# Packing the in-unit field pairs four to a duo with 64x64 matmuls, and the shorter round plan that results

A Trainium2 kernel in raw Bass, reviewed for correctness before it was run.

## The reference

~~~python
import numpy as np
import jax
import jax.numpy as jnp
def _softmax(x, axis=-1):
    return jax.nn.softmax(x, axis=axis)
def _gelu(x):
    return jax.nn.gelu(x, approximate=True)
def _silu(x):
    return jax.nn.silu(x)
def _sigmoid(x):
    return jax.nn.sigmoid(x)
def _layernorm(x, axis=-1, eps=1e-05):
    m = jnp.mean(x, axis=axis, keepdims=True)
    v = jnp.var(x, axis=axis, keepdims=True)
    return (x - m) / jnp.sqrt(v + eps)
def _scatter_add(tgt, idx, src, axis=0):
    return tgt.at[idx].add(src)
def _segment_sum(src, seg, n):
    return jax.ops.segment_sum(src, seg, n)
kernel_name = 'mk_dlrm_tower_d1_rec_r8_2623c5'
def setup_inputs(seed: int=0):
    np.random.seed(seed)
    _w = jnp.asarray
    def _rec_inputs():
        import jax
        import jax.numpy as jnp
        _tk = jax.random.key(seed)
        dense_ctx = jax.random.normal(jax.random.fold_in(_tk, 190), (512, 16), jnp.float32)
        ids = jnp.stack([jax.random.randint(jax.random.fold_in(_tk, 200 + f), (512,), 0, v, jnp.int32) for f, v in enumerate([125000, 12500, 1000, 1000, 1000, 125000, 1250, 12500, 1250, 12500, 12500, 125000, 1000, 12500, 1250, 12500, 1250, 1000, 1250, 1250, 1250, 1250, 1250, 1250, 1000, 1250, 12500, 1000, 1000, 1000, 1250, 1250, 1000, 1000, 1000, 1000, 1000, 1000, 1250, 1250])], axis=1)
        tbl_0 = 0.05 * jax.random.normal(jax.random.fold_in(_tk, 500 + 0), (125000, 64), jnp.float32)
        tbl_1 = 0.05 * jax.random.normal(jax.random.fold_in(_tk, 500 + 1), (12500, 64), jnp.float32)
        tbl_2 = 0.05 * jax.random.normal(jax.random.fold_in(_tk, 500 + 2), (1000, 64), jnp.float32)
        tbl_3 = 0.05 * jax.random.normal(jax.random.fold_in(_tk, 500 + 3), (1000, 64), jnp.float32)
        tbl_4 = 0.05 * jax.random.normal(jax.random.fold_in(_tk, 500 + 4), (1000, 64), jnp.float32)
        tbl_5 = 0.05 * jax.random.normal(jax.random.fold_in(_tk, 500 + 5), (125000, 64), jnp.float32)
        tbl_6 = 0.05 * jax.random.normal(jax.random.fold_in(_tk, 500 + 6), (1250, 64), jnp.float32)
        tbl_7 = 0.05 * jax.random.normal(jax.random.fold_in(_tk, 500 + 7), (12500, 64), jnp.float32)
        tbl_8 = 0.05 * jax.random.normal(jax.random.fold_in(_tk, 500 + 8), (1250, 64), jnp.float32)
        tbl_9 = 0.05 * jax.random.normal(jax.random.fold_in(_tk, 500 + 9), (12500, 64), jnp.float32)
        tbl_10 = 0.05 * jax.random.normal(jax.random.fold_in(_tk, 500 + 10), (12500, 64), jnp.float32)
        tbl_11 = 0.05 * jax.random.normal(jax.random.fold_in(_tk, 500 + 11), (125000, 64), jnp.float32)
        tbl_12 = 0.05 * jax.random.normal(jax.random.fold_in(_tk, 500 + 12), (1000, 64), jnp.float32)
        tbl_13 = 0.05 * jax.random.normal(jax.random.fold_in(_tk, 500 + 13), (12500, 64), jnp.float32)
        tbl_14 = 0.05 * jax.random.normal(jax.random.fold_in(_tk, 500 + 14), (1250, 64), jnp.float32)
        tbl_15 = 0.05 * jax.random.normal(jax.random.fold_in(_tk, 500 + 15), (12500, 64), jnp.float32)
        tbl_16 = 0.05 * jax.random.normal(jax.random.fold_in(_tk, 500 + 16), (1250, 64), jnp.float32)
        tbl_17 = 0.05 * jax.random.normal(jax.random.fold_in(_tk, 500 + 17), (1000, 64), jnp.float32)
        tbl_18 = 0.05 * jax.random.normal(jax.random.fold_in(_tk, 500 + 18), (1250, 64), jnp.float32)
        tbl_19 = 0.05 * jax.random.normal(jax.random.fold_in(_tk, 500 + 19), (1250, 64), jnp.float32)
        tbl_20 = 0.05 * jax.random.normal(jax.random.fold_in(_tk, 500 + 20), (1250, 64), jnp.float32)
        tbl_21 = 0.05 * jax.random.normal(jax.random.fold_in(_tk, 500 + 21), (1250, 64), jnp.float32)
        tbl_22 = 0.05 * jax.random.normal(jax.random.fold_in(_tk, 500 + 22), (1250, 64), jnp.float32)
        tbl_23 = 0.05 * jax.random.normal(jax.random.fold_in(_tk, 500 + 23), (1250, 64), jnp.float32)
        tbl_24 = 0.05 * jax.random.normal(jax.random.fold_in(_tk, 500 + 24), (1000, 64), jnp.float32)
        tbl_25 = 0.05 * jax.random.normal(jax.random.fold_in(_tk, 500 + 25), (1250, 64), jnp.float32)
        tbl_26 = 0.05 * jax.random.normal(jax.random.fold_in(_tk, 500 + 26), (12500, 64), jnp.float32)
        tbl_27 = 0.05 * jax.random.normal(jax.random.fold_in(_tk, 500 + 27), (1000, 64), jnp.float32)
        tbl_28 = 0.05 * jax.random.normal(jax.random.fold_in(_tk, 500 + 28), (1000, 64), jnp.float32)
        tbl_29 = 0.05 * jax.random.normal(jax.random.fold_in(_tk, 500 + 29), (1000, 64), jnp.float32)
        tbl_30 = 0.05 * jax.random.normal(jax.random.fold_in(_tk, 500 + 30), (1250, 64), jnp.float32)
        tbl_31 = 0.05 * jax.random.normal(jax.random.fold_in(_tk, 500 + 31), (1250, 64), jnp.float32)
        tbl_32 = 0.05 * jax.random.normal(jax.random.fold_in(_tk, 500 + 32), (1000, 64), jnp.float32)
        tbl_33 = 0.05 * jax.random.normal(jax.random.fold_in(_tk, 500 + 33), (1000, 64), jnp.float32)
        tbl_34 = 0.05 * jax.random.normal(jax.random.fold_in(_tk, 500 + 34), (1000, 64), jnp.float32)
        tbl_35 = 0.05 * jax.random.normal(jax.random.fold_in(_tk, 500 + 35), (1000, 64), jnp.float32)
        tbl_36 = 0.05 * jax.random.normal(jax.random.fold_in(_tk, 500 + 36), (1000, 64), jnp.float32)
        tbl_37 = 0.05 * jax.random.normal(jax.random.fold_in(_tk, 500 + 37), (1000, 64), jnp.float32)
        tbl_38 = 0.05 * jax.random.normal(jax.random.fold_in(_tk, 500 + 38), (1250, 64), jnp.float32)
        tbl_39 = 0.05 * jax.random.normal(jax.random.fold_in(_tk, 500 + 39), (1250, 64), jnp.float32)
        _rk = jax.random.fold_in(_tk, 7)
        W_top1 = 0.0354441 * jax.random.normal(jax.random.fold_in(_tk, 801), (796, 512), jnp.float32)
        W_top2 = 0.0441942 * jax.random.normal(jax.random.fold_in(_tk, 802), (512, 256), jnp.float32)
        W_top3 = 0.0625 * jax.random.normal(jax.random.fold_in(_tk, 803), (256, 1), jnp.float32)
        b_top1 = jnp.zeros((512,), jnp.float32)
        b_top2 = jnp.zeros((256,), jnp.float32)
        return (dense_ctx, ids, tbl_0, tbl_1, tbl_2, tbl_3, tbl_4, tbl_5, tbl_6, tbl_7, tbl_8, tbl_9, tbl_10, tbl_11, tbl_12, tbl_13, tbl_14, tbl_15, tbl_16, tbl_17, tbl_18, tbl_19, tbl_20, tbl_21, tbl_22, tbl_23, tbl_24, tbl_25, tbl_26, tbl_27, tbl_28, tbl_29, tbl_30, tbl_31, tbl_32, tbl_33, tbl_34, tbl_35, tbl_36, tbl_37, tbl_38, tbl_39, W_top1, b_top1, W_top2, b_top2, W_top3)
    dense_ctx, ids, tbl_0, tbl_1, tbl_2, tbl_3, tbl_4, tbl_5, tbl_6, tbl_7, tbl_8, tbl_9, tbl_10, tbl_11, tbl_12, tbl_13, tbl_14, tbl_15, tbl_16, tbl_17, tbl_18, tbl_19, tbl_20, tbl_21, tbl_22, tbl_23, tbl_24, tbl_25, tbl_26, tbl_27, tbl_28, tbl_29, tbl_30, tbl_31, tbl_32, tbl_33, tbl_34, tbl_35, tbl_36, tbl_37, tbl_38, tbl_39, W_top1, b_top1, W_top2, b_top2, W_top3 = _rec_inputs()
    def _L0_rec_setup():
        import jax, jax.numpy as jnp
        import numpy as np
        def _pair_indices(num_fields):
            i_idx, j_idx = np.triu_indices(num_fields, k=1)
            return (jnp.asarray(i_idx), jnp.asarray(j_idx))
        key = jax.random.key(seed)
        k1, k2 = jax.random.split(key)
        B, F, D = (256, 40, 64)
        P = F * (F - 1) // 2
        x = jax.random.normal(k1, (B, F, D), dtype=jnp.float32)
        W = jax.random.normal(k2, (P, D, D), dtype=jnp.float32) * (1.0 / np.sqrt(D))
        return {'x': x, 'W': W}
    _L0_rec_all = _L0_rec_setup()
    _L0_rec_in = {k: v for k, v in _L0_rec_all.items() if k in ('W',)}
    del _L0_rec_all
    return {'dense_ctx': dense_ctx, 'ids': ids, 'tbl_0': tbl_0, 'tbl_1': tbl_1, 'tbl_2': tbl_2, 'tbl_3': tbl_3, 'tbl_4': tbl_4, 'tbl_5': tbl_5, 'tbl_6': tbl_6, 'tbl_7': tbl_7, 'tbl_8': tbl_8, 'tbl_9': tbl_9, 'tbl_10': tbl_10, 'tbl_11': tbl_11, 'tbl_12': tbl_12, 'tbl_13': tbl_13, 'tbl_14': tbl_14, 'tbl_15': tbl_15, 'tbl_16': tbl_16, 'tbl_17': tbl_17, 'tbl_18': tbl_18, 'tbl_19': tbl_19, 'tbl_20': tbl_20, 'tbl_21': tbl_21, 'tbl_22': tbl_22, 'tbl_23': tbl_23, 'tbl_24': tbl_24, 'tbl_25': tbl_25, 'tbl_26': tbl_26, 'tbl_27': tbl_27, 'tbl_28': tbl_28, 'tbl_29': tbl_29, 'tbl_30': tbl_30, 'tbl_31': tbl_31, 'tbl_32': tbl_32, 'tbl_33': tbl_33, 'tbl_34': tbl_34, 'tbl_35': tbl_35, 'tbl_36': tbl_36, 'tbl_37': tbl_37, 'tbl_38': tbl_38, 'tbl_39': tbl_39, 'W_top1': W_top1, 'b_top1': b_top1, 'W_top2': W_top2, 'b_top2': b_top2, 'W_top3': W_top3, 'L0_rec_W': _L0_rec_in['W']}
def reference(dense_ctx, ids, tbl_0, tbl_1, tbl_2, tbl_3, tbl_4, tbl_5, tbl_6, tbl_7, tbl_8, tbl_9, tbl_10, tbl_11, tbl_12, tbl_13, tbl_14, tbl_15, tbl_16, tbl_17, tbl_18, tbl_19, tbl_20, tbl_21, tbl_22, tbl_23, tbl_24, tbl_25, tbl_26, tbl_27, tbl_28, tbl_29, tbl_30, tbl_31, tbl_32, tbl_33, tbl_34, tbl_35, tbl_36, tbl_37, tbl_38, tbl_39, W_top1, b_top1, W_top2, b_top2, W_top3, L0_rec_W):
    import jax
    import jax.numpy as jnp
    def _L0_rec_ref(x, W):
        import jax, jax.numpy as jnp
        import numpy as np
        def _pair_indices(num_fields):
            i_idx, j_idx = np.triu_indices(num_fields, k=1)
            return (jnp.asarray(i_idx), jnp.asarray(j_idx))
        B, F, D = x.shape
        i_idx, j_idx = _pair_indices(F)
        vi = x[:, i_idx, :]
        vj = x[:, j_idx, :]
        viW = jnp.einsum('bpd,pde->bpe', vi, W)
        out = jnp.einsum('bpe,bpe->bp', viW, vj)
        return out
    e = jnp.stack([tbl_0[ids[:, 0]], tbl_1[ids[:, 1]], tbl_2[ids[:, 2]], tbl_3[ids[:, 3]], tbl_4[ids[:, 4]], tbl_5[ids[:, 5]], tbl_6[ids[:, 6]], tbl_7[ids[:, 7]], tbl_8[ids[:, 8]], tbl_9[ids[:, 9]], tbl_10[ids[:, 10]], tbl_11[ids[:, 11]], tbl_12[ids[:, 12]], tbl_13[ids[:, 13]], tbl_14[ids[:, 14]], tbl_15[ids[:, 15]], tbl_16[ids[:, 16]], tbl_17[ids[:, 17]], tbl_18[ids[:, 18]], tbl_19[ids[:, 19]], tbl_20[ids[:, 20]], tbl_21[ids[:, 21]], tbl_22[ids[:, 22]], tbl_23[ids[:, 23]], tbl_24[ids[:, 24]], tbl_25[ids[:, 25]], tbl_26[ids[:, 26]], tbl_27[ids[:, 27]], tbl_28[ids[:, 28]], tbl_29[ids[:, 29]], tbl_30[ids[:, 30]], tbl_31[ids[:, 31]], tbl_32[ids[:, 32]], tbl_33[ids[:, 33]], tbl_34[ids[:, 34]], tbl_35[ids[:, 35]], tbl_36[ids[:, 36]], tbl_37[ids[:, 37]], tbl_38[ids[:, 38]], tbl_39[ids[:, 39]]], axis=1)
    z = _L0_rec_ref(e, L0_rec_W)
    z = z.reshape(z.shape[0], -1)
    h = jnp.concatenate([z, dense_ctx], axis=1)
    h = jnp.maximum(h @ W_top1 + b_top1, 0.0)
    h = jnp.maximum(h @ W_top2 + b_top2, 0.0)
    y = h @ W_top3
    return y
_drawn_inputs = setup_inputs
def setup_inputs(seed=0):
    import zlib
    import numpy as np
    out = dict(_drawn_inputs(seed))
    spreads = {'b_top1': (0.0, 0.1), 'b_top2': (0.0, 0.1)}
    factors = {}
    for name, (base, spread) in spreads.items():
        noise = np.random.default_rng([zlib.crc32(name.encode()), seed]).standard_normal(out[name].shape)
        drawn = base * np.exp(spread * noise) if base else spread * noise
        out[name] = jnp.asarray(drawn.astype(out[name].dtype))
    for name, factor in factors.items():
        out[name] = (out[name] * factor).astype(out[name].dtype)
    return out
~~~

## The kernel before

This version passed the check below.

~~~python
from contextlib import ExitStack
import concourse.bass as bass
from concourse import mybir
F32 = mybir.dt.float32
I32 = mybir.dt.int32
ALU = mybir.AluOpType
ACT = mybir.ActivationFunctionType
ROWS = 128
BANK = 512
FIELDS = 40
DIM = 64
BATCH = 512
DENSE = 16
CHUNKS = BATCH // ROWS
UNITS = FIELDS // 2
QUAD = 32
ROUND = 4
DUO_SLOTS = 3
PROD_ROUNDS = 4
PROD_SLOTS = PROD_ROUNDS * ROUND
LAG = 2
GATHER_SLOTS = 4
W_SLOTS = 8
PAIRED = 12
QUADS = (UNITS - PAIRED) // 2
BLOCK_ROUNDS = QUAD // 4
DENSE_AT = 104
GATHERS_A_ROUND = 2
def pair_index(i, j):
    return i * FIELDS - i * (i + 1) // 2 + (j - i - 1)
HOT_FIELDS = [2, 3, 4, 12]
HOT_UNITS = len(HOT_FIELDS) // 2
LANES = 125
HOT_SLOTS = 3
FIELD_ORDER = HOT_FIELDS + [f for f in range(FIELDS) if f not in HOT_FIELDS]
def fields_of(u):
    return FIELD_ORDER[2 * u], FIELD_ORDER[2 * u + 1]
class Plan:
    def __init__(self):
        pairs = []
        for u in range(PAIRED):
            pairs += [("pair", k, u) for k in range(u)]
            if u % 2:
                pairs.append(("own", u - 1, u))
        assert len(pairs) % ROUND == 0
        self.rounds = [pairs[i:i + ROUND] for i in range(0, len(pairs), ROUND)]
        self.quad_start = []
        inside = []
        for c in range(QUADS):
            u = PAIRED + 2 * c
            self.quad_start.append(len(self.rounds))
            inside += [("pair", u, u + 1), ("own", u, u + 1)]
            if len(inside) == ROUND:
                self.rounds.append(inside)
                inside = []
            for k in range(0, u, 2):
                self.rounds.append([("low", k, c), ("low", k + 1, c), ("high", k, c), ("high", k + 1, c)])
        assert not inside
        self.duos = [d for r in self.rounds for d in r]
        self.blocks = -(-len(self.rounds) // BLOCK_ROUNDS)
        self.tail_rows = 4 * (len(self.rounds) - BLOCK_ROUNDS * (self.blocks - 1))
        self.first_shared = self.quad_start[1] - 2
        left = CHUNKS * 2 * (UNITS - PAIRED - 4)
        self.added = []
        for r in range(self.first_shared, len(self.rounds)):
            left -= GATHERS_A_ROUND
            if self.is_quad(r) and (left <= 0 or r % 2 == 0):
                self.added.append(r)
    def is_quad(self, r):
        return self.rounds[r][0][0] == "low"
    def first_round(self, u):
        if u >= PAIRED:
            return self.quad_start[(u - PAIRED) // 2]
        return next(d for d, duo in enumerate(self.duos) if u in duo[1:]) // ROUND
    def transposed_at(self, u):
        if u >= PAIRED:
            return ROUND * (self.first_round(u) - 2 + u % 2)
        return next(d for d, duo in enumerate(self.duos) if u in duo[1:])
    def tile_pairs(self, d, half):
        kind, k, c = self.duos[d]
        if kind == "own":
            a, b = fields_of(c if half else k)
            return ((b, a, slice(0, DIM)), None) if half else (None, (a, b, slice(0, DIM)))
        i = fields_of(k)[half]
        if kind == "pair":
            return tuple((i, j, slice(0, DIM)) for j in fields_of(c))
        part = slice(0, DIM // 2) if kind == "low" else slice(DIM // 2, DIM)
        u = PAIRED + 2 * c
        return tuple((i, j, part) for j in fields_of(u) + fields_of(u + 1))
    def place(self, d, half):
        r, n = divmod(d, ROUND)
        row = 4 * (r % BLOCK_ROUNDS)
        if not self.is_quad(r):
            row += 2 * (n // 2)
        return r // BLOCK_ROUNDS, 2 * (n % 2) + half, row
def dlrm_tower(nc, ids, hot_ids, lane_rows, tables, w1_in, w2_in, head_in, dense_in, w_in, identity, selector, out):
    plan = Plan()
    NBLK = plan.blocks
    H1 = w1_in.shape[2]
    H2 = w2_in.shape[2]
    M1, M2 = H1 // ROWS, H2 // ROWS
    TAIL_K = DENSE_AT + DENSE
    with ExitStack() as ctx:
        def sb(name, shape, dt=F32):
            return ctx.enter_context(nc.sbuf_tensor(name, shape, dt))
        def psum(name, shape):
            return ctx.enter_context(nc.psum_tensor(name, shape, F32))
        def sem(name):
            return ctx.enter_context(nc.semaphore(name))
        ids_sb = sb("ids_sb", [ROWS, CHUNKS, FIELDS], I32)
        ident = sb("ident", [ROWS, ROWS])
        select = sb("select", [ROWS, 2, 2 * QUAD])
        per_lane = lane_rows.shape[1]
        hot_ids_sb = sb("hot_ids_sb", [LANES, HOT_UNITS, 2, BATCH], I32)
        lane_rows_sb = sb("lane_rows_sb", [LANES, per_lane])
        hot_tables = sb("hot_tables", [LANES, HOT_UNITS, 2, per_lane * DIM])
        hot = sb("hot", [LANES, HOT_SLOTS, 2, BATCH])
        gathered = sb("gathered", [ROWS, GATHER_SLOTS, CHUNKS, 2 * DIM])
        x = sb("x", [ROWS, UNITS, BATCH])
        x_quad = sb("x_quad", [ROWS, 2 * QUADS, BATCH])
        w = sb("w", [ROWS, W_SLOTS, ROUND, ROWS])
        prod = sb("prod", [ROWS, PROD_SLOTS, 2, BATCH])
        zT = sb("zT", [ROWS, NBLK, BATCH])
        w1 = sb("w1", [ROWS, NBLK, H1])
        w2 = sb("w2", [ROWS, M1, H2])
        head = sb("head", [ROWS, M1 + 2 * M2])
        y_row = sb("y_row", [1, BATCH])
        h1 = [prod[:, m // 2, m % 2, :] for m in range(M1)]
        h2 = [prod[:, M1 // 2 + m // 2, m % 2, :] for m in range(M2)]
        b1, b2, w3 = head[:, 0:M1], head[:, M1:M1 + M2], head[:, M1 + M2:M1 + 2 * M2]
        y_ps = psum("y_ps", [ROWS, DUO_SLOTS, 2, BANK])
        z_ps = psum("z_ps", [ROWS, BANK])
        t_ps = psum("t_ps", [ROWS, BANK])
        h1_ps = [t_ps[:, :], y_ps[:, 0, 0, :], y_ps[:, 0, 1, :], y_ps[:, 1, 0, :]]
        h2_ps = [y_ps[:, 1, 1, :], y_ps[:, 2, 0, :]]
        out_ps = y_ps[0:1, 2, 1, :]
        assert M1 == len(h1_ps) and M2 == len(h2_ps)
        ids_loaded = sem("ids_loaded")
        ident_loaded = sem("ident_loaded")
        select_loaded = sem("select_loaded")
        head_loaded = sem("head_loaded")
        w1_loaded = sem("w1_loaded")
        dense_loaded = sem("dense_loaded")
        lane_rows_loaded = sem("lane_rows_loaded")
        hot_ids_loaded = [sem(f"hot_ids_loaded{u}") for u in range(HOT_UNITS)]
        hot_tables_loaded = [sem(f"hot_tables_loaded{u}") for u in range(HOT_UNITS)]
        hot_ready = sem("hot_ready")
        hot_used = sem("hot_used")
        w_loaded = [sem(f"w_loaded{s}") for s in range(W_SLOTS)]
        unit_gathered = [sem(f"unit_gathered{s}") for s in range(GATHER_SLOTS)]
        unit_transposed = sem("unit_transposed")
        x_ready = sem("x_ready")
        quad_ready = sem("quad_ready")
        y_ready = sem("y_ready")
        prod_ready = sem("prod_ready")
        added = sem("added")
        summed = sem("summed")
        z_saved = sem("z_saved")
        tail_saved = sem("tail_saved")
        h1_summed = sem("h1_summed")
        h1_ready = sem("h1_ready")
        h2_summed = sem("h2_summed")
        h2_ready = sem("h2_ready")
        out_summed = sem("out_summed")
        out_ready = sem("out_ready")
        out_stored = sem("out_stored")
        block = ctx.enter_context(nc.Block())
        @block.sync
        def _(sp):
            sp.dma_start(ids_sb[:, :, :], ids).then_inc(ids_loaded, 16)
            for u in range(HOT_UNITS):
                sp.dma_start(hot_ids_sb[:, u, :, :],
                             hot_ids[u:u + 1, :, :].broadcast_to([LANES, 2, BATCH])).then_inc(hot_ids_loaded[u], 16)
            sp.dma_start(ident[:, :], identity).then_inc(ident_loaded, 16)
            for r in range(len(plan.rounds)):
                slot = r % W_SLOTS
                if r == 2:
                    sp.wait_ge(x_ready, 1)
                if r >= W_SLOTS:
                    sp.wait_ge(y_ready, ROUND * (r - W_SLOTS + 1))
                sp.dma_start(w[:, slot, :, :], w_in[:, ROUND * r:ROUND * (r + 1), :]).then_inc(w_loaded[slot], 16)
            sp.wait_ge(out_ready, 1)
            sp.dma_start(out.rearrange("b o -> o b"), y_row[:, :]).then_inc(out_stored, 16)
            sp.wait_ge(out_stored, 16)
        @block.gpsimd
        def _(pool):
            pool.wait_ge(ids_loaded, 16)
            def gather(g):
                u, part = divmod(g, 2 * CHUNKS)
                s, c = divmod(part, CHUNKS)
                f = fields_of(u)[s]
                slot = u % GATHER_SLOTS
                if part == 0 and u > HOT_UNITS:
                    before = (u - 1 - HOT_UNITS) // GATHER_SLOTS + 1
                    pool.wait_ge(unit_gathered[(u - 1) % GATHER_SLOTS], 16 * 2 * CHUNKS * before)
                if part == 0 and u >= HOT_UNITS + GATHER_SLOTS:
                    pool.wait_ge(unit_transposed, u - HOT_UNITS - GATHER_SLOTS + 1)
                nc.gpsimd.indirect_dma_start(
                    gathered[:, slot, c, s * DIM:(s + 1) * DIM], None, tables[f][:, :],
                    bass.IndirectOffsetOnAxis(ap=ids_sb[:, c, f:f + 1], axis=0),
                ).then_inc(unit_gathered[slot], 16)
            gathers = 2 * CHUNKS * UNITS
            g = 2 * CHUNKS * HOT_UNITS
            while g < 2 * CHUNKS * (PAIRED + 4):
                gather(g)
                g += 1
            for r in range(plan.first_shared, len(plan.rounds)):
                for _ in range(GATHERS_A_ROUND):
                    if g < gathers:
                        gather(g)
                        g += 1
                if r in plan.added:
                    for n in range(2):
                        low = (ROUND * r + n) % PROD_SLOTS
                        high = low + 2
                        pool.wait_ge(prod_ready, ROUND * r + n + 3)
                        nc.gpsimd.tensor_tensor(prod[:, low, :, :], prod[:, low, :, :], prod[:, high, :, :],
                                                ALU.add).then_inc(added, 1)
        @block.scalar
        def _(act):
            act.dma_start(lane_rows_sb[:, :], lane_rows).then_inc(lane_rows_loaded, 16)
            for u in range(HOT_UNITS):
                for s, f in enumerate(fields_of(u)):
                    act.dma_start(hot_tables[:, u, s, :],
                                  tables[f].rearrange("(p q) e -> p (q e)", q=per_lane)).then_inc(
                                      hot_tables_loaded[u], 16)
            act.dma_start(select[:, :, :], selector).then_inc(select_loaded, 16)
            act.dma_start(head[:, :], head_in).then_inc(head_loaded, 16)
            act.dma_start(zT[DENSE_AT:TAIL_K, NBLK - 1, :], dense_in).then_inc(dense_loaded, 16)
            def save_x(u):
                if u < HOT_UNITS:
                    act.wait_ge(hot_used, per_lane * (u + 1))
                else:
                    act.wait_ge(unit_transposed, u - HOT_UNITS + 1)
                nc.scalar.copy(x[:, u, :], t_ps[:, :]).then_inc(x_ready, 1)
                if u >= PAIRED:
                    act.wait_ge(x_ready, u + 1)
                    for s in range(2):
                        for h in range(2):
                            n = 2 * (u % 2) + s
                            last = nc.scalar.copy(x_quad[n * QUAD:(n + 1) * QUAD, u - PAIRED - u % 2 + h, :],
                                                  x[s * DIM + h * QUAD:s * DIM + (h + 1) * QUAD, u, :])
                    last.then_inc(quad_ready, 1)
            def save_z(b):
                act.wait_ge(summed, BLOCK_ROUNDS * (b + 1))
                nc.scalar.copy(zT[:, b, :], z_ps[:, :]).then_inc(z_saved, 1)
            for r in range(len(plan.rounds)):
                for d in range(ROUND * r, ROUND * (r + 1)):
                    for u in range(UNITS):
                        if plan.transposed_at(u) == d:
                            save_x(u)
                if r == 12:
                    act.dma_start(w1[:, :, :], w1_in).then_inc(w1_loaded, 16)
                    act.dma_start(w2[:, :, :], w2_in).then_inc(w1_loaded, 16)
                if (r - LAG) % BLOCK_ROUNDS == BLOCK_ROUNDS - 1 and r >= LAG:
                    save_z((r - LAG) // BLOCK_ROUNDS)
            act.wait_ge(summed, len(plan.rounds))
            nc.scalar.copy(zT[0:3 * QUAD, NBLK - 1, :], z_ps[0:3 * QUAD, :]).then_inc(z_saved, 1)
            act.wait_ge(head_loaded, 16)
            for m in range(M1):
                act.wait_ge(h1_summed, m + 1)
                nc.scalar.activation(h1[m], h1_ps[m], ACT.Relu, bias=b1[:, m:m + 1]).then_inc(h1_ready, 1)
            for m in range(M2):
                act.wait_ge(h2_summed, m + 1)
                nc.scalar.activation(h2[m], h2_ps[m], ACT.Relu, bias=b2[:, m:m + 1]).then_inc(h2_ready, 1)
            act.wait_ge(out_summed, 1)
            nc.scalar.copy(y_row[:, :], out_ps).then_inc(out_ready, 1)
        @block.vector
        def _(dve):
            dve.wait_ge(lane_rows_loaded, 16)
            for u in range(HOT_UNITS):
                dve.wait_ge(hot_ids_loaded[u], 16)
                for q in range(per_lane):
                    n = per_lane * u + q
                    if n >= HOT_SLOTS:
                        dve.wait_ge(hot_used, n - HOT_SLOTS + 1)
                    nc.vector.tensor_scalar(hot[:, n % HOT_SLOTS, :, :], hot_ids_sb[:, u, :, :],
                                            lane_rows_sb[:, q:q + 1], None, ALU.is_equal).then_inc(hot_ready, 1)
            have = {"x": 0, "quads": 0}
            for d, (kind, k, c) in enumerate(plan.duos):
                r = d // ROUND
                if kind in ("low", "high"):
                    if c >= have["quads"]:
                        have["quads"] = c + 1
                        dve.wait_ge(quad_ready, 2 * have["quads"])
                    n = 2 * c if kind == "low" else 2 * c + 1
                    factor = x_quad[:, n:n + 1, :].broadcast_to([ROWS, 2, BATCH])
                else:
                    if c >= have["x"]:
                        have["x"] = c + 1
                        dve.wait_ge(x_ready, have["x"])
                    if kind == "own":
                        factor = x[:, k:k + 2, :]
                    else:
                        factor = x[:, c:c + 1, :].broadcast_to([ROWS, 2, BATCH])
                dve.wait_ge(y_ready, d + 1)
                if d % ROUND == 0 and r >= PROD_ROUNDS:
                    dve.wait_ge(summed, r - PROD_ROUNDS + 1)
                nc.vector.tensor_tensor(prod[:, d % PROD_SLOTS, :, :], y_ps[:, d % DUO_SLOTS, :, :], factor,
                                        ALU.mult).then_inc(prod_ready, 1)
            dve.wait_ge(summed, len(plan.rounds))
            nc.vector.tensor_copy(zT[3 * QUAD:3 * QUAD + plan.tail_rows, NBLK - 1, :],
                                  z_ps[3 * QUAD:3 * QUAD + plan.tail_rows, :]).then_inc(tail_saved, 1)
        @block.tensor
        def _(pe):
            def pick_unit(u):
                pe.wait_ge(hot_tables_loaded[u], 32)
                if u:
                    pe.wait_ge(x_ready, u)
                for q in range(per_lane):
                    n = per_lane * u + q
                    pe.wait_ge(hot_ready, n + 1)
                    for s in range(2):
                        last = nc.tensor.matmul(t_ps[s * DIM:(s + 1) * DIM, :],
                                                hot_tables[:, u, s, q * DIM:(q + 1) * DIM],
                                                hot[:, n % HOT_SLOTS, s, :], start=q == 0, stop=q == per_lane - 1)
                    last.then_inc(hot_used, 1)
            def transpose_unit(u):
                turn = (u - HOT_UNITS) // GATHER_SLOTS + 1
                pe.wait_ge(unit_gathered[u % GATHER_SLOTS], 16 * 2 * CHUNKS * turn)
                pe.wait_ge(x_ready, u)
                for c in range(CHUNKS):
                    last = nc.tensor.transpose(t_ps[:, c * ROWS:(c + 1) * ROWS],
                                               gathered[:, u % GATHER_SLOTS, c, :], ident[:, :])
                last.then_inc(unit_transposed, 1)
            have = {"x": 0}
            def interact(d):
                kind, k, c = plan.duos[d]
                r = d // ROUND
                if d % ROUND == 0:
                    pe.wait_ge(w_loaded[r % W_SLOTS], 16 * (r // W_SLOTS + 1))
                need = (c if kind == "own" else k) + 1
                if need > have["x"]:
                    pe.wait_ge(x_ready, need)
                    have["x"] = need
                if d >= DUO_SLOTS:
                    pe.wait_ge(prod_ready, d - DUO_SLOTS + 1)
                for half in range(2):
                    rows = slice(half * DIM, half * DIM + DIM)
                    u = k + half if kind == "own" else k
                    last = nc.tensor.matmul(y_ps[:, d % DUO_SLOTS, half, :], w[rows, r % W_SLOTS, d % ROUND, :],
                                            x[rows, u, :], start=True, stop=True)
                last.then_inc(y_ready, 1)
            def sum_round(r):
                b, _, row = plan.place(ROUND * r, 0)
                quad = plan.is_quad(r)
                if row == 0 and b:
                    pe.wait_ge(z_saved, b)
                closes = row == QUAD - 4 or r == len(plan.rounds) - 1
                if r in plan.added:
                    pe.wait_ge(added, 2 * (plan.added.index(r) + 1))
                    duos = range(ROUND * r, ROUND * r + 2)
                else:
                    pe.wait_ge(prod_ready, ROUND * (r + 1))
                    duos = range(ROUND * r, ROUND * (r + 1))
                for d in duos:
                    for half in range(2):
                        _, q, row = plan.place(d, half)
                        last = nc.tensor.matmul(z_ps[q * QUAD:(q + 1) * QUAD, :],
                                                select[:, 1 if quad else 0, QUAD - row:2 * QUAD - row],
                                                prod[:, d % PROD_SLOTS, half, :],
                                                start=(r % BLOCK_ROUNDS == 0 and d < ROUND * r + 2),
                                                stop=closes and d >= duos[-1] - 1)
                last.then_inc(summed, 1)
            def layer1(m, blocks):
                for b in blocks:
                    rows = slice(0, TAIL_K if b == NBLK - 1 else ROWS)
                    last = nc.tensor.matmul(h1_ps[m], w1[rows, b, m * ROWS:(m + 1) * ROWS], zT[rows, b, :],
                                            start=(b == 0), stop=(b == NBLK - 1))
                return last
            pe.wait_ge(ident_loaded, 16)
            for r in range(len(plan.rounds)):
                for d in range(ROUND * r, ROUND * (r + 1)):
                    for u in range(UNITS):
                        if plan.transposed_at(u) == d:
                            if u < HOT_UNITS:
                                pick_unit(u)
                            else:
                                transpose_unit(u)
                    interact(d)
                if r == LAG:
                    pe.wait_ge(select_loaded, 16)
                if r >= LAG:
                    sum_round(r - LAG)
            sum_round(len(plan.rounds) - LAG)
            pe.wait_ge(w1_loaded, 32)
            pe.wait_ge(z_saved, NBLK - 1)
            layer1(0, range(NBLK - 1))
            for r in range(len(plan.rounds) - LAG + 1, len(plan.rounds)):
                sum_round(r)
            for m in range(1, M1):
                layer1(m, range(NBLK - 1))
            pe.wait_ge(dense_loaded, 16)
            pe.wait_ge(z_saved, NBLK)
            pe.wait_ge(tail_saved, 1)
            for m in range(M1):
                layer1(m, [NBLK - 1]).then_inc(h1_summed, 1)
            for m in range(M2):
                for k in range(M1):
                    if m == 0:
                        pe.wait_ge(h1_ready, k + 1)
                    last = nc.tensor.matmul(h2_ps[m], w2[:, k, m * ROWS:(m + 1) * ROWS], h1[k],
                                            start=(k == 0), stop=(k == M1 - 1))
                last.then_inc(h2_summed, 1)
            pe.wait_ge(head_loaded, 16)
            for k in range(M2):
                pe.wait_ge(h2_ready, k + 1)
                last = nc.tensor.matmul(out_ps, w3[:, k:k + 1], h2[k], start=(k == 0), stop=(k == M2 - 1))
            last.then_inc(out_summed, 1)
def kernel(**inputs):
    import numpy as np
    import concourse.bacc as bacc
    from concourse.bass_utils import run_bass_kernel_spmd
    plan = Plan()
    identity = np.eye(ROWS, dtype=np.float32)
    selector = np.zeros((ROWS, 2, 2 * QUAD), np.float32)
    for e in range(ROWS):
        selector[e, 0, QUAD + e // DIM] = 1.0
        selector[e, 1, QUAD + e // QUAD] = 1.0
    W = np.asarray(inputs["L0_rec_W"])
    w_rows = np.zeros((ROWS, len(plan.duos), ROWS), np.float32)
    W_top1 = np.asarray(inputs["W_top1"])
    w1_rows = np.zeros((ROWS, plan.blocks, W_top1.shape[1]), np.float32)
    for d in range(len(plan.duos)):
        for half in range(2):
            b, q, row = plan.place(d, half)
            for side, pair in enumerate(plan.tile_pairs(d, half)):
                if pair is None:
                    continue
                i, j, part = pair
                p = pair_index(min(i, j), max(i, j))
                n = part.stop - part.start
                w_rows[half * DIM:(half + 1) * DIM, d, side * n:(side + 1) * n] = (W[p] if i < j else W[p].T)[:, part]
                w1_rows[q * QUAD + row + side, b] = W_top1[p]
    pairs = FIELDS * (FIELDS - 1) // 2
    w1_rows[DENSE_AT:DENSE_AT + DENSE, plan.blocks - 1] = W_top1[pairs:]
    def by_rows(a):
        a = np.asarray(a)
        return a.reshape(-1, ROWS, a.shape[-1] if a.ndim > 1 else 1).transpose(1, 0, 2)
    w2_rows = by_rows(inputs["W_top2"])
    head = np.concatenate([by_rows(inputs[n])[:, :, 0] for n in ("b_top1", "b_top2", "W_top3")], axis=1)
    nc = bacc.Bacc("TRN2", target_bir_lowering=False, num_devices=1)
    arrays = {}
    def given(name, array):
        array = np.ascontiguousarray(array)
        arrays[name] = array
        return nc.dram_tensor(name, array.shape, mybir.dt.from_np(array.dtype), kind="ExternalInput").ap()
    hot_rows = inputs[f"tbl_{HOT_FIELDS[0]}"].shape[0]
    lane_rows = np.arange(hot_rows, dtype=np.float32).reshape(LANES, -1)
    hot_ids = np.asarray(inputs["ids"])[:, HOT_FIELDS].T.reshape(HOT_UNITS, 2, BATCH)
    tables = [given(f"in_tbl_{f}", inputs[f"tbl_{f}"]) for f in range(FIELDS)]
    ids = given("ids_rows", np.asarray(inputs["ids"]).reshape(CHUNKS, ROWS, FIELDS).transpose(1, 0, 2))
    out = nc.dram_tensor("out_0", (BATCH, 1), F32, kind="ExternalOutput").ap()
    dlrm_tower(nc, ids, given("hot_ids", hot_ids), given("lane_rows", lane_rows), tables, given("w1_rows", w1_rows), given("w2_rows", w2_rows), given("head_rows", head),
               given("dense_rows", np.asarray(inputs["dense_ctx"]).T), given("w_rows", w_rows),
               given("identity", identity), given("selector", selector), out)
    r = run_bass_kernel_spmd(nc, [arrays], core_ids=[0])
    return r.results[0]["out_0"]
~~~

## The change

Each "own" duo handled the two in-unit pairs of two units and left half of its output rows on zero weights. The change adds a "four" duo that computes the in-unit pairs of four consecutive units at once. It uses four 64x64 matmuls into the two banks of one `y_ps` slot, then two half-partition multiplies on the Vector engine. Two "own" duos remain at the end to fill the last mixed round, so the plan needs fewer duos and one round less.

~~~diff
--- before.py
+++ after.py
@@ -39,18 +39,22 @@
     def __init__(self):
         pairs = []
         for u in range(PAIRED):
             pairs += [("pair", k, u) for k in range(u)]
-            if u % 2:
-                pairs.append(("own", u - 1, u))
-        assert len(pairs) % ROUND == 0
-        self.rounds = [pairs[i:i + ROUND] for i in range(0, len(pairs), ROUND)]
+            if u % 4 == 3:
+                pairs.append(("four", u - 3, u))
+        full = len(pairs) // ROUND
+        self.rounds = [pairs[i * ROUND:(i + 1) * ROUND] for i in range(full)]
         self.quad_start = []
-        inside = []
+        inside = pairs[full * ROUND:]
         for c in range(QUADS):
             u = PAIRED + 2 * c
             self.quad_start.append(len(self.rounds))
-            inside += [("pair", u, u + 1), ("own", u, u + 1)]
+            inside.append(("pair", u, u + 1))
+            if c == QUADS - 1:
+                inside += [("own", u - 2, u - 1), ("own", u, u + 1)]
+            elif u % 4 == 2 and u + 2 < UNITS:
+                inside.append(("four", u - 2, u + 1))
             if len(inside) == ROUND:
                 self.rounds.append(inside)
                 inside = []
             for k in range(0, u, 2):
@@ -80,8 +84,11 @@
         kind, k, c = self.duos[d]
         if kind == "own":
             a, b = fields_of(c if half else k)
             return ((b, a, slice(0, DIM)), None) if half else (None, (a, b, slice(0, DIM)))
+        if kind == "four":
+            upper, lower = fields_of(k + 2 * half), fields_of(k + 2 * half + 1)
+            return (lower[1], lower[0], slice(0, DIM)), (upper[0], upper[1], slice(0, DIM))
         i = fields_of(k)[half]
         if kind == "pair":
             return tuple((i, j, slice(0, DIM)) for j in fields_of(c))
         part = slice(0, DIM // 2) if kind == "low" else slice(DIM // 2, DIM)
@@ -290,13 +297,19 @@
                         have["x"] = c + 1
                         dve.wait_ge(x_ready, have["x"])
                     if kind == "own":
                         factor = x[:, k:k + 2, :]
-                    else:
+                    elif kind == "pair":
                         factor = x[:, c:c + 1, :].broadcast_to([ROWS, 2, BATCH])
                 dve.wait_ge(y_ready, d + 1)
                 if d % ROUND == 0 and r >= PROD_ROUNDS:
                     dve.wait_ge(summed, r - PROD_ROUNDS + 1)
+                if kind == "four":
+                    nc.vector.tensor_tensor(prod[0:DIM, d % PROD_SLOTS, :, :], y_ps[0:DIM, d % DUO_SLOTS, :, :],
+                                            x[0:DIM, k + 1:k + 4:2, :], ALU.mult)
+                    nc.vector.tensor_tensor(prod[DIM:ROWS, d % PROD_SLOTS, :, :], y_ps[DIM:ROWS, d % DUO_SLOTS, :, :],
+                                            x[DIM:ROWS, k:k + 3:2, :], ALU.mult).then_inc(prod_ready, 1)
+                    continue
                 nc.vector.tensor_tensor(prod[:, d % PROD_SLOTS, :, :], y_ps[:, d % DUO_SLOTS, :, :], factor,
                                         ALU.mult).then_inc(prod_ready, 1)
             dve.wait_ge(summed, len(plan.rounds))
             nc.vector.tensor_copy(zT[3 * QUAD:3 * QUAD + plan.tail_rows, NBLK - 1, :],
@@ -328,14 +341,24 @@
                 kind, k, c = plan.duos[d]
                 r = d // ROUND
                 if d % ROUND == 0:
                     pe.wait_ge(w_loaded[r % W_SLOTS], 16 * (r // W_SLOTS + 1))
-                need = (c if kind == "own" else k) + 1
+                need = (c if kind in ("own", "four") else k) + 1
                 if need > have["x"]:
                     pe.wait_ge(x_ready, need)
                     have["x"] = need
                 if d >= DUO_SLOTS:
                     pe.wait_ge(prod_ready, d - DUO_SLOTS + 1)
+                if kind == "four":
+                    for half in range(2):
+                        for side in range(2):
+                            rows = slice((1 - side) * DIM, (2 - side) * DIM)
+                            last = nc.tensor.matmul(
+                                y_ps[side * DIM:(side + 1) * DIM, d % DUO_SLOTS, half, :],
+                                w[rows, r % W_SLOTS, d % ROUND, half * DIM:(half + 1) * DIM],
+                                x[rows, k + 2 * half + 1 - side, :], start=True, stop=True)
+                    last.then_inc(y_ready, 1)
+                    return
                 for half in range(2):
                     rows = slice(half * DIM, half * DIM + DIM)
                     u = k + half if kind == "own" else k
                     last = nc.tensor.matmul(y_ps[:, d % DUO_SLOTS, half, :], w[rows, r % W_SLOTS, d % ROUND, :],
@@ -429,9 +452,10 @@
                     continue
                 i, j, part = pair
                 p = pair_index(min(i, j), max(i, j))
                 n = part.stop - part.start
-                w_rows[half * DIM:(half + 1) * DIM, d, side * n:(side + 1) * n] = (W[p] if i < j else W[p].T)[:, part]
+                rows, at = (1 - side, half) if plan.duos[d][0] == "four" else (half, side)
+                w_rows[rows * DIM:(rows + 1) * DIM, d, at * n:(at + 1) * n] = (W[p] if i < j else W[p].T)[:, part]
                 w1_rows[q * QUAD + row + side, b] = W_top1[p]
     pairs = FIELDS * (FIELDS - 1) // 2
     w1_rows[DENSE_AT:DENSE_AT + DENSE, plan.blocks - 1] = W_top1[pairs:]
     def by_rows(a):
~~~

## The check

The check is the build for the chip, then a run in the instruction-level simulator with its race detector on. The run must end, and the outputs must be finite and agree with the reference within bounds. The ways it can end:

A. it passes
B. a data race: two accesses to the same memory (SBUF, PSUM or DRAM) that nothing orders, a PSUM bank conflict among them
C. a semaphore race: a wait that different increments can meet, or an increment or clear that is not ordered with a wait and can change what the wait sees
D. deadlock or hang: instructions wait on each other for ever, whether the build finds the cycle, the simulator stops, or the run times out
E. NaN or inf turns up in an output or on the way
F. wrong values: finite, but they differ from the reference by more than the check allows
G. a read of memory that was never written or still holds another tile's data, or an access out of bounds
H. the build refuses the kernel: no space, an operand or instruction that the hardware rules do not allow, or a check of the builder such as low-precision accumulation
I. the chip stops the program with an error

## The review, before the run

**Recount of the plan.** The paired part now has 66 pair duos and 3 fours, 69 in all. That gives `full` = 17 rounds, with `("four", 8, 11)` left in `inside`.
- c=0 adds one pair, then 6 quad rounds (17..22).
- c=1 adds a pair and `("four", 12, 15)`, which closes round 23. Rounds 24..30 follow.
- c=2 holds one pair and emits rounds 31..38.
- c=3 adds a pair and two owns, which close round 39. Rounds 40..48 follow.

`assert not inside` holds. The total is 196 duos in 49 rounds; before it was 200 duos in 50 rounds. `blocks` stays 7, and `tail_rows` falls from 8 to 4.

**Checked and found safe**
- Indices of "four": side 0 contracts partitions 64..127 of unit k+2·half+1 (`lower[1]`) into `y_ps[0:64]`. The product is taken with `x[0:DIM, k+1:k+4:2, :]`, which is `lower[0]`. Side 1 mirrors this with `upper`.
- Weights: `rows, at = (1 - side, half)` fills four distinct 64x64 blocks that match the `w[rows, ..., half * DIM:...]` reads. `place` and `w1_rows` still agree through `side`.
- PSUM: the two matmuls of one half share a bank but write different quadrants, so each `start=True` clears only its own bits. They come from different row tiles, a small doubt.
- `y_ready` and `prod_ready` rise once per duo. The first half multiply carries no increment, but the second follows it in order on the same engine. ScalarE already uses this form for the four `x_quad` copies before `quad_ready`.
- `x_ready`: DVE waits for c+1 and PE for `need` = c+1 on a four, which covers all four units.
- Transposes stay in order: unit 11 at duo 57, 12 at 60, 13 at 64, 14 at 84. Gathers for units 16..19 fall in rounds 21..36, ahead of their transposes in rounds 29, 30, 37 and 38.
- `added`: rounds 23 and 39 are not quads, and Pool waits and PE waits use the same list.
- VectorE inputs are one PSUM and one SBUF operand on equal start partitions.

**Least trusted: the block saves on ScalarE, which the change does not touch.** The loop `for r in range(len(plan.rounds))` calls `save_z` when `(r - LAG) % BLOCK_ROUNDS == BLOCK_ROUNDS - 1`. With LAG = 2 this is r = 9, 17, 25, 33, 41 and 49, for blocks 0..5. With 50 rounds, r = 49 was the last trip. With 49 rounds the loop ends at r = 48, so `save_z(5)` is never emitted. `z_saved` reaches 5 inside the loop.

ScalarE then runs `act.wait_ge(summed, len(plan.rounds))`, which needs 49. On PE, the loop ends with `sum_round(46)`. The next call, `sum_round(47)`, brings `summed` to 48. PE then stops at `pe.wait_ge(z_saved, NBLK - 1)`, which needs 6. Round 48 is summed only after that wait, and `sum_round(48)` has row 0 and b = 6, so it asks for `z_saved` 6 as well.

PE therefore holds `summed` at 48 while ScalarE holds `z_saved` at 5. The only remaining increment of `z_saved` lies behind `summed` 49. VectorE also waits for `summed` 49 before its tail copy, and SP waits for `out_ready`. Nothing else can raise either semaphore.

**A second fault behind it.** `DENSE_AT` is still 104, but the tail copy now fills only `zT[96:100, 6]`. Rows 100..103 are never written, yet `layer1` reads rows 0..119 of that block. Zero weights do not cancel NaN in the simulator. This read comes after the blocked wait, so the hang shows first.

Chances: A 1%, B 3%, C 1%, D 89%, E 1%, F 1%, G 2%, H 2%, I 0%.

Forecast: D

## The result

The version deadlocked.

~~~text
DeadlockException: Deadlock detected!
simulate(): machine quiescent with 31 timeline(s) still parked — deadlock:
  core 0 I-1306: parked on SemWait { wait: SyncWait { sync_type: semaphore, id: 131, ant_name: Some("summed"), wait_mode: sem_ge_imm, wait_value: Some(49), wait_reg: None }, receive_overhead_ns: 7 }
  core 0 I-148: parked on SemWait { wait: SyncWait { sync_type: semaphore, id: 139, ant_name: Some("out_ready"), wait_mode: sem_ge_imm, wait_value: Some(1), wait_reg: None }, receive_overhead_ns: 0 }
  core 0 I-2497: parked on DeviceAcquire { device: Engine { engine: PE, component: WAIT_STAGE }, role: OTHER, parts: DeviceParts { mask: 65535, mode: 0 } }
  core 0 I-2497: parked on SemWait { wait: SyncWait { sync_type: semaphore, id: 132, ant_name: Some("z_saved"), wait_mode: sem_ge_imm, wait_value: Some(6), wait_reg: None }, receive_overhead_ns: 29 }
  core 0 I-2498: parked on DeviceAcquire { device: Engine { engine: PE, component: WAIT_STAGE }, role: OTHER, parts: DeviceParts { mask: 65535, mode: 0 } }
  core 0 I-2499: parked on DeviceAcquire { device: Engine { engine: PE, component: WAIT_STAGE }, role: OTHER, parts: DeviceParts { mask: 65535, mode: 0 } }
  core 0 I-2500: parked on DeviceAcquire { device: Engine { engine: PE, component: WAIT_STAGE }, role: OTHER, parts: DeviceParts { mask: 65535, mode: 0 } }
  core 0 I-2501: parked on DeviceAcquire { device: Engine { engine: PE, component: WAIT_STAGE }, role: OTHER, parts: DeviceParts { mask: 65535, mode: 0 } }
  core 0 I-2502: parked on DeviceAcquire { device: Engine { engine: PE, component: WAIT_STAGE }, role: OTHER, parts: DeviceParts { mask: 65535, mode: 0 } }
  core 0 I-2504: parked on DeviceAcquire { device: Engine { engine: PE, component: WAIT_STAGE }, role: OTHER, parts: DeviceParts { mask: 65535, mode: 0 } }
  core 0 I-2554: parked on DeviceAcquire { device: Engine { engine: DVE, component: WAIT_STAGE }, role: OTHER, parts: DeviceParts { mask: 65535, mode: 0 } }
  core 0 I-2565: parked on SemWait { wait: SyncWait { sync_type: semaphore, id: 96, ant_name: Some("barrier_Pool_Activation_PE_DVE_SP_gather"), wait_mode: sem_ge_imm, wait_value: Some(4), wait_reg: None }, receive_overhead_ns: 8 }
  core 0 I-795: parked on SemWait { wait: SyncWait { sync_type: semaphore, id: 131, ant_name: Some("summed"), wait_mode: sem_ge_imm, wait_value: Some(49), wait_reg: None }, receive_overhead_ns: 8 }
  core 0 I-797: parked on DeviceAcquire { device: Engine { engine: Activation, component: WAIT_STAGE }, role: OTHER, parts: DeviceParts { mask: 65535, mode: 0 } }
  Core 0: ACT waits for PE, PE waits for ACT.
[cut]
~~~

## The repair

A later version passed the same check. Against the failing version:

~~~diff
--- before.py
+++ after.py
@@ -261,6 +261,8 @@
                     act.dma_start(w2[:, :, :], w2_in).then_inc(w1_loaded, 16)
                 if (r - LAG) % BLOCK_ROUNDS == BLOCK_ROUNDS - 1 and r >= LAG:
                     save_z((r - LAG) // BLOCK_ROUNDS)
+            if (len(plan.rounds) - LAG) // BLOCK_ROUNDS < NBLK - 1:
+                save_z(NBLK - 2)
             act.wait_ge(summed, len(plan.rounds))
             nc.scalar.copy(zT[0:3 * QUAD, NBLK - 1, :], z_ps[0:3 * QUAD, :]).then_inc(z_saved, 1)
             act.wait_ge(head_loaded, 16)
@@ -312,8 +314,8 @@
                 nc.vector.tensor_tensor(prod[:, d % PROD_SLOTS, :, :], y_ps[:, d % DUO_SLOTS, :, :], factor,
                                         ALU.mult).then_inc(prod_ready, 1)
             dve.wait_ge(summed, len(plan.rounds))
-            nc.vector.tensor_copy(zT[3 * QUAD:3 * QUAD + plan.tail_rows, NBLK - 1, :],
-                                  z_ps[3 * QUAD:3 * QUAD + plan.tail_rows, :]).then_inc(tail_saved, 1)
+            nc.vector.tensor_copy(zT[3 * QUAD:DENSE_AT, NBLK - 1, :],
+                                  z_ps[3 * QUAD:DENSE_AT, :]).then_inc(tail_saved, 1)
         @block.tensor
         def _(pe):
             def pick_unit(u):
~~~

## Which parts matter

Each of these was run through the same check:

- only the part of the repair at lines 264 to 264 (from `act.wait_ge(summed, len(plan.rounds))`) of the failing version: read memory that it had not written, or went out of bounds ("RuntimeError: Attempt to read data for sbuf tensor zT (id: 18) accessed memory that's partially uninitialized")
- only the part of the repair at lines 315 to 316 (from `nc.vector.tensor_copy(zT[3 * QUAD:3 * QUAD + plan.tail_rows, NBLK - 1,`) of the failing version: deadlocked, as before

## Why

The change shortens the plan from 50 rounds to 49. The drain code after the round loops does not follow that change.

**The missing save.** `BLOCK_ROUNDS` is 8 and `LAG` is 2. ScalarE calls `save_z((r - LAG) // BLOCK_ROUNDS)` only inside `for r in range(len(plan.rounds)):`, when `(r - LAG) % BLOCK_ROUNDS == BLOCK_ROUNDS - 1`. That is at r = 9, 17, 25, 33, 41 and 49, for blocks 0 to 5. With 50 rounds the last trip is r = 49, so all six saves are emitted. With 49 rounds the last trip is r = 48. `save_z(5)` is never emitted, and the loop leaves `z_saved` at 5. `NBLK` is still 7.

**The cycle, in code order.**
- ScalarE, after its loop, reaches `act.wait_ge(summed, len(plan.rounds))`, which asks for 49. Its next increment of `z_saved` is on the copy after that wait.
- PE, after its loop, runs `sum_round(len(plan.rounds) - LAG)`, which is round 47. That brings `summed` to 48.
- PE then waits at `pe.wait_ge(z_saved, NBLK - 1)`, which asks for 6. The sum of round 48, which would bring `summed` to 49, comes later in PE's code.

So ScalarE waits for an increment behind PE's wait, and PE waits for one behind ScalarE's wait. The message agrees: a wait on `summed` for 49, a wait on `z_saved` for 6, and "ACT waits for PE, PE waits for ACT." The second wait on `summed` for 49 fits VectorE's tail copy. The wait on `out_ready` is SP's, before its final store. Both are victims, not members of the cycle.

**What removes it.** The repair adds a test before ScalarE's last wait on `summed`. `(49 - 2) // 8` is 5, which is less than 6, so `save_z(NBLK - 2)` is emitted. It waits for `summed` 48, which PE has already reached, and raises `z_saved` to 6. PE goes on to round 48 and the cycle is gone. With 50 rounds the test gives 6 < 6 and adds nothing. This is a cure: block 5 had otherwise not been copied to `zT` at all.

**The second part of the repair removes another fault.** `tail_rows` fell from 8 to 4, so the old tail copy writes rows 96 to 99 of the last block. The dense rows start at `DENSE_AT`, 104. `layer1` reads rows 0 to 119, so rows 100 to 103 had no writer. The repair copies rows 96 to 103. Round 48 writes the whole fourth quadrant of `z_ps` with `start`. The selector columns for rows 4 to 31 are zero there, so the four extra rows hold zeros for finite products, against zero weights in `w1_rows`. That is also a cure, since the bytes now have a writer.

**The runs of parts decide.** The widened copy alone still deadlocks. The added save alone ends the deadlock and leads to "Attempt to read data for sbuf tensor zT (id: 18) accessed memory that's partially uninitialized". Both parts are needed to pass, but only the first concerns the reported deadlock.

The "four" matmuls, multiplies and weight packing are untouched by the repair, and the repaired version passes. They enter the fault only through the number of rounds.

The tool output is cut, so not every parked timeline is visible.

## On a chip

The same waits would block on a chip, because no instruction outside the cycle raises `summed` to 49 or `z_saved` to 6; this rests on the code, and the Trainium skill's page "Debugging Trainium Hangs" names unsatisfiable semaphore waits as a cause of hangs. A chip run was not run. With only the deadlock cured, the unwritten `zT` rows would enter the matmul against zero weights; what they would hold on a chip is not shown.

## The review in hindsight

The review was right, in both letter and cause. The deciding step was to recount the plan to 49 rounds and then list the trips on which the unchanged ScalarE code saves a block: "r = 9, 17, 25, 33, 41 and 49". Setting that list against a last trip of r = 48 showed that `save_z(5)` is not emitted.

The review then placed PE's wait for `z_saved` 6 before the sum of round 48, and ScalarE's wait for `summed` 49 before its next increment. That closed the cycle, and the tool message names the same two semaphores and values.

It also found the unwritten rows 100 to 103 and ranked them behind the hang, as the runs of parts confirm. One detail differs: it argued that "Zero weights do not cancel NaN in the simulator", while the run with only the added save shows the simulator refusing the read itself. That touches neither the forecast nor the order of the two faults.

## What to carry to other kernels

When a change alters a trip count, recompute every action in unchanged code that fires on a remainder or a lag, and check that its last firing still lies inside the loop. Compare the total increments emitted with the largest value waited for, on each engine's code after the loop. Recompute sizes derived from the last partial block too: here a shorter tail left a gap below a fixed offset, a separate fault that the deadlock had hidden.
